# A change to a kernel

A Trainium2 kernel in raw Bass. Each change is traced through the code before it is run; then its result is given, and at the end why.

## The inputs

From the reference program:

~~~python
kernel_name = 'mk_decoder_preln_d2_seqx_r8_6e50c3'
~~~

The reference program's inputs, by name, type and shape:

~~~text
x: float32 [2, 256, 512]
ctx_4096: float32 [2, 512, 512]
L0_attn_wq: float32 [512, 512]
L0_attn_wk: float32 [512, 16]
L0_attn_wv: float32 [512, 16]
L0_attn_wo: float32 [512, 512]
L0_xattn_x1_scale: float32 [1]
L0_xattn_x1_zp: float32 [1]
L0_xattn_x2_scale: float32 [1]
L0_xattn_x2_zp: float32 [1]
L0_ffn_W_base: float32 [512, 512]
L0_ffn_b_base: float32 [512]
L0_ffn_W_router: float32 [8, 512]
L0_ffn_A: float32 [8, 16, 512]
L0_ffn_B: float32 [8, 512, 16]
L1_attn_wq: float32 [512, 512]
L1_attn_bq: float32 [512]
L1_attn_wk: float32 [512, 512]
L1_attn_bk: float32 [512]
L1_attn_wv: float32 [512, 512]
L1_attn_bv: float32 [512]
L1_attn_wl: float32 [512, 512]
L1_attn_bl: float32 [512]
L1_xattn_Wq: float32 [1536, 512]
L1_xattn_Wk: float32 [384, 512]
L1_xattn_Wv: float32 [384, 512]
L1_xattn_Wo: float32 [512, 1536]
L1_ffn_W_org: float32 [512, 512]
L1_ffn_lora_down: float32 [8, 512, 64]
L1_ffn_lora_up: float32 [8, 64, 512]
L1_ffn_lora_keys: float32 [8, 128]
L1_ffn_Wq: float32 [128, 512]
~~~

## The kernel

This version passes the check below. Parts that the changes do not touch are left out, as marked.

~~~python
from contextlib import ExitStack
import math
import concourse.bass as bass
from concourse import mybir
F32 = mybir.dt.float32
F32R = mybir.dt.float32r
BF16 = mybir.dt.bfloat16
ALU = mybir.AluOpType
ACT = mybir.ActivationFunctionType
AX = mybir.AxisListType.X
D = 512
B = 2
T = 256
P = 128
NI = T // P
C = D // P
NH, HD = 32, 16
NG = P // 4
KV, GQ, XD = 4, 4, 96
CTX = 512
SX = CTX + T
E0, R0 = 8, 16
E1, R1 = 8, 64
EPS = 1e-5
BIG = 2.0 ** 100
ROUND = 12582912.0
PAIRS1 = [(0, 0), (0, 1), (0, 2), (1, 0), (1, 1), (2, 0)]
ROWS1 = 4 + 16 * len(PAIRS1)
SX_SCALE = 1.0 / math.sqrt(XD)
ITEMS = [("wq0", 4, 512, 0), ("wkv0", 4, 32, 1), ("ctxn0", 4, 512, None), ("ctxn1", 4, 512, None), ("wo0", 4, 512, 2),
# ... lines 31 to 35 left out
LOW_ON_VECTOR = ("wq0", "wk1")
ITEM = {name: k for k, (name, _, _, _) in enumerate(ITEMS)}
SCHEDULE = [("norm", 0, 0), ("turn", 0, 0), ("w", "wq0"), ("norm", 0, 1), ("w", "wkv0"), ("consts",), ("qkv0", 0), ("turn", 0, 1), ("qkv0", 1),
# ... lines 39 to 47 left out
UNITS4 = [(kv, b) for kv in range(KV) for b in range(B)]
# ... lines 49 to 75 left out
def program(nc, dram, out, counts, schedule):
    found, total, sems = {}, {}, {}
    ctx = ExitStack()
    def semaphore(kind):
        if kind not in sems:
            sems[kind] = ctx.enter_context(nc.semaphore(kind))
        return sems[kind]
    def ev(kind, *key, by=1):
        total[kind] = total.get(kind, 0) + by
        found[(kind, *key)] = total[kind]
        return semaphore(kind), by
    def on(kind, *key):
        return semaphore(kind), counts.get((kind, *key), 1)
    def so_far(kind):
        return semaphore(kind), total[kind]
    place, banks_of = {}, {}
    def bank(pe, ring, key, *drains):
        n = banks_of.get(id(ring), 0)
        banks_of[id(ring)] = n + 1
        tile, readers = ring[n % len(ring)]
        for reader in readers:
            pe.wait_ge(*on(*reader))
        readers[:] = drains
        place[key] = tile
        return tile
    with ctx:
        def sb(name, shape, dt=F32):
            return ctx.enter_context(nc.sbuf_tensor(name, shape, dt))
        X = sb("X", [P, B * NI, D])
        H = sb("H", [P, NI, D])
        HH = sb("HH", [P, B, C, T], F32R)
        HL = sb("HL", [P, B, C, T], F32R)
        STK = sb("STK", [P, 16384], F32R)
        STAGE = [sb(f"stage{n}", [P, 2048]) for n in range(2)]
        WH = [sb(f"WH{n}", [P, 2048], F32R) for n in range(3)]
        WL = [sb(f"WL{n}", [P, 2048], F32R) for n in range(3)]
        PT = [sb(f"PT{n}", [P, 1536]) for n in range(2)]
        VX = sb("VX", [P, 5184])
        SG = sb("SG", [P, 2048], F32R)
        ON = sb("ON", [P, 1024])
# ... lines 116 to 118 left out
        MT = sb("MT", [NH, T], F32R)
        MX = sb("MX", [P, B, NI, NH])
        DIAG = sb("DIAG", [P, 2, 512], BF16)
# ... lines 122 to 143 left out
        ringA = [(ctx.enter_context(nc.psum_tensor(f"psA{n}", [P, 512], F32)), []) for n in range(5)]
        ringB = [(ctx.enter_context(nc.psum_tensor(f"psB{n}", [P, 512], F32)), []) for n in range(3)]
        def q2n(b):
            return VX[:, b * 1024:(b + 1) * 1024].bitcast(BF16).rearrange("p (c n) -> p c n", c=C)
        def corr(b):
            return VX[:, 2048 + b * 512:2560 + b * 512]
        bias0 = VX[:, 3072:3584]
        def q1t(b):
            return VX[:, 3584 + b * 512:4096 + b * 512].bitcast(BF16).rearrange("p (c t) -> p c t", c=C)
        q1n = VX[:, 4608:5120].bitcast(BF16).rearrange("p (i n) -> p i n", i=NI)
        VP = VX[:, 0:NG * 17].rearrange("p (g d) -> p g d", d=17)
        OTS = VX[:, 1088:1088 + 4096].rearrange("p (h t) -> p h t", t=P)
        def vx(b):
            return VX[:, b * 2328:(b + 1) * 2328].rearrange("p (s k d) -> p s k d", s=6, k=KV)
        def qs0(b):
            return STK[:, b * 8192:(b + 1) * 8192].rearrange("p (h t) -> p h t", h=NH)
        def st1(u, what):
            o = (u % 3) * 8192 + what * 4096
            return STK[:, :].bitcast(BF16)[:, o:o + 4096].rearrange("p (h t) -> p h t", h=NH)
        def group(u, what, rows, g):
            o = (u % 3) * 8192 + what * 4096 + g
            return STK[:, :].bitcast(BF16)[rows, o:o + 32 * 127 + 1:32]
        v1 = STK[0:HD, 12288:16384].bitcast(F32)
        def kx(b, half):
            o = b * 6144 + half * 3072
            return STK[:, o:o + 3072].rearrange("p (k s) -> p k s", k=KV)
        def qx(n, half):
            o = 12288 + (n % 2) * 2048 + half * 1024
            return STK[:, o:o + 1024].rearrange("p (h t) -> p h t", h=GQ)
        sg4 = SG[:, :].rearrange("p (s m t) -> p s m t", s=2, m=C)
# ... lines 174 to 176 left out
        def sent0(g):
            return ON[g % 2 * 32:g % 2 * 32 + 2 * HD, :].rearrange("p (h t) -> p h t", h=4)
        def item(name):
            _, r, c, slot = ITEMS[ITEM[name]]
            return tuple(w[slot][:, 0:r * c].rearrange("p (r c) -> p r c", r=r) for w in (WH, WL))
        def plain(ap):
            return ap.bitcast(F32)
        last_use = {"wq0": ("p_v0", 1), "wkv0": ("p_v0", 1), "wo0": ("p_y", "out0", 1, 1), "wbase": ("p_y", "ffn0", 1, 1),
                    "wexp": ("p_g0", 1), "wexpb": ("p_y", "ffn0", 1, 1), "wq1": ("p_q1", 1, 0, 1), "wk1": ("p_q1", 1, 1, 1),
                    "wv1": ("p_q1", 1, 2, 1), "wxk": ("p_kx", "kvlat", 1, 3), "wxv": ("p_vx", "kvlat", 1, 1),
                    "ctxt0": ("p_vx", "kvctx", 0, 3), "ctxt1": ("p_vx", "kvctx", 1, 3)}
        for kv in range(KV):
            last_use[f"wxq{kv}"] = ("p_q4", kv, 1, 1)
            last_use[f"wxo{kv}"] = ("p_y", "out4", kv, 1, 1)
        scratch0 = nc.dram_tensor("scratch0", (B, 2, D, T), F32, kind="Internal").ap()
        scratch1 = nc.dram_tensor("scratch1", (B, 2, 3, NI, HD, NH // C, C * P), BF16, kind="Internal").ap()
        scratch1v = nc.dram_tensor("scratch1v", (B, NI, HD, NH // C, C * P), F32, kind="Internal").ap()
        scratch3 = nc.dram_tensor("scratch3", (B, 2, D, T), F32, kind="Internal").ap()
        scratch2 = nc.dram_tensor("scratch2", (B * NI, D, P), F32, kind="Internal").ap()
# ... lines 196 to 204 left out
        def _(pe):
            def split_mm(o, sh, sl, mh, ml, first, last):
                pe.matmul(o, sh, mh, start=first, stop=False)
                pe.matmul(o, sh, ml, start=False, stop=False)
                return pe.matmul(o, sl, mh, start=False, stop=last)
# ... lines 210 to 224 left out
            def scores1(pe, u, g4):
                if g4 == 0:
                    pe.wait_ge(*on(f"d_l1_{u % 3}", u))
                t = bank(pe, ringA, ("s1", u, g4), ("m1", u, g4))
                for j in range(4):
                    g = 4 * g4 + j
                    last = pe.matmul(t[:, j * P:(j + 1) * P], group(u, 0, slice(0, 4 + HD), g), group(u, 1, slice(0, 4 + HD), g), start=True, stop=True)
                last.then_inc(*ev("p_s1", u, g4))
            def turn1(pe, u):
                pe.wait_ge(*on("d_v1", u))
                t = bank(pe, ringA, ("v1", u), ("vp", u))
                for g in range(NG):
                    last = pe.transpose(t[:, g * HD:(g + 1) * HD], v1[:, g:g + 32 * 127 + 1:32], ident[0:HD, 0:HD])
                last.then_inc(*ev("p_v1", u))
            def scores4(pe, kv, b, n):
                i, h, j = n // 8, n // 2 % 4, n % 2
                if n == 0:
                    pe.wait_ge(*on("q4_low", kv, b, 1))
                    pe.wait_ge(*on("kx_low", "kvlat", b, KV - 1))
                t = bank(pe, ringA, ("s4", kv, b, n), ("m4", kv, b, n))
                pe.matmul(t[:, 0:384], qx(2 * kv + b, 0)[0:XD, h, i * P:(i + 1) * P], kx(b, 0)[0:XD, kv, j * 384:(j + 1) * 384],
                          start=True, stop=True).then_inc(*ev("p_s4", kv, b, n))
            def values0(pe, b, g):
                pt = PT[g % 2]
                pe.wait_ge(*on("e0", b, g, 2))
                for j in range(2):
                    t = bank(pe, ringB, ("o0", b, g, j), ("on0", b, g, j))
                    tv = t[0:2 * HD, :].rearrange("p (h q) -> p h q", h=2)
                    late = pt[:, 1024 + j * T:1024 + (j + 1) * T].rearrange("p (h q) -> p h q", h=2)
                    pe.matmul(t[0:2 * HD, :], V0[:, b, 0, :], pt[:, j * 512:(j + 1) * 512], start=True, stop=False, skip_group_check=True)
                    pe.matmul(tv[:, :, P:T], V0[:, b, 1, :], late, start=False, stop=True, skip_group_check=True).then_inc(*ev("p_o0", b, g, j))
            pe.wait_ge(*on("ident"))
            for step in schedule:
# ... lines 258 to 442 left out
                elif what in ("kvctx", "kvlat"):
# ... lines 444 to 448 left out
                    else:
                        pe.wait_ge(*on("h_low", 4, b, NI - 1))
                        xh, xl = HH[:, b, :, :], HL[:, b, :, :]
                        n, tiles = T, 2
                    pe.wait_ge(*on("split", "wxk"))
                    wh, wl = item("wxk")
                    for kv in range(KV):
                        t = bank(pe, ringA, (what, b, kv), ("kx_low", what, b, kv))
                        for c in range(C):
                            last = split_mm(t[0:XD, 0:n], wh[:, c, kv * XD:(kv + 1) * XD], wl[:, c, kv * XD:(kv + 1) * XD],
                                            xh[:, c, :], xl[:, c, :], c == 0, c == C - 1)
                        last.then_inc(*ev("p_kx", what, b, kv))
                    pe.wait_ge(*on("split", "wxv"))
                    wh, wl = item("wxv")
                    for st in range(tiles):
                        t = bank(pe, ringA, (what, "v", b, st), ("vx", what, b, st))
                        for c in range(C):
                            last = split_mm(t[:, 0:KV * XD], xh[:, c, st * P:(st + 1) * P], xl[:, c, st * P:(st + 1) * P],
                                            wh[:, c, :], wl[:, c, :], c == 0, c == C - 1)
                        last.then_inc(*ev("p_vx", what, b, st))
                elif what == "q4":
                    kv, b, j = k
                    pe.wait_ge(*on("split", f"wxq{kv}"))
                    pe.wait_ge(*on("h_low", 4, b, NI - 1))
                    wh, wl = item(f"wxq{kv}")
                    t = bank(pe, ringA, ("q4", kv, b, j), ("q4_low", kv, b, j))
                    for h in range(2):
                        f = (2 * j + h) * XD
                        for c in range(C):
                            last = split_mm(t[0:XD, h * T:(h + 1) * T], wh[:, c, f:f + XD], wl[:, c, f:f + XD],
                                            HH[:, b, c, :], HL[:, b, c, :], c == 0, c == C - 1)
                    last.then_inc(*ev("p_q4", kv, b, j))
                elif what == "smax4":
# ... lines 482 to 489 left out
                elif what == "att4":
                    kv, b, other, h0, h1 = k
                    n = 2 * kv + b
                    if h0 == 0:
                        pe.wait_ge(*on("d_m4", kv, b))
                        pe.wait_ge(*on("vx", "kvlat", b, 1))
                        pe.wait_ge(*on("kx_ones"))
                        for i in range(NI):
                            bank(pe, ringB, ("o4", kv, b, i), ("on4", kv, b, i))
                    def values4(h):
                        pt = PT[h % 2][:, :].rearrange("p (s q) -> p s q", q=T)
                        pe.wait_ge(*on("e4", kv, b, h, 2))
                        for i in range(NI):
                            for st in range(6):
                                last = pe.matmul(place[("o4", kv, b, i)][:, h * (XD + 1):(h + 1) * (XD + 1)], pt[:, st, i * P:(i + 1) * P], vx(b)[:, st, kv, :],
                                                 start=st == 0, stop=st == 5)
                        last.then_inc(*ev("p_o4", kv, b, h))
                    for h in range(h0, h1):
                        for s2 in range(3):
                            t = bank(pe, ringA, ("t4", kv, b, h, s2), ("e4", kv, b, h, s2))
                            for j in range(2):
                                o = t[:, j * T:(j + 1) * T]
                                ks = slice((2 * s2 + j) * P, (2 * s2 + j + 1) * P)
                                pe.matmul(o, kx(b, 0)[0:XD + 1, kv, ks], qx(n, 0)[0:XD + 1, h, :], start=True, stop=False)
                                pe.matmul(o, kx(b, 0)[0:XD, kv, ks], qx(n, 1)[0:XD, h, :], start=False, stop=False)
                                last = pe.matmul(o, kx(b, 1)[0:XD, kv, ks], qx(n, 0)[0:XD, h, :], start=False, stop=True)
                            last.then_inc(*ev("p_t4", kv, b, h, s2))
                            if other:
                                scores4(pe, *other, 4 * h + s2)
                        if other:
                            scores4(pe, *other, 4 * h + 3)
                        if h >= 1:
                            values4(h - 1)
                    if h1 == GQ:
                        values4(GQ - 1)
                elif what == "turn4":
                    kv, b = k
                    for i in range(NI):
# ... lines 528 to 587 left out
        def _(act):
            def turned1(act, u):
                act.wait_ge(*on("p_v1", u))
                if u:
                    act.wait_ge(*on("p_o1", u - 1, 7))
                act.wait_ge(*on("vp_ones"))
                act.activation(VP[:, :, 0:HD], place[("v1", u)][:, :].rearrange("p (g d) -> p g d", d=HD), ACT.Copy).then_inc(*ev("vp", u))
            def high0(act, b, c):
                act.wait_ge(*on("p_v0", b))
                act.wait_ge(*on("normed0", b, c))
                act.activation(HH[:, b, c, :], on0, ACT.Copy).then_inc(*ev("ot0_high", b, c))
            def outs1(act, u, g4):
                act.wait_ge(*on("p_o1", u, g4))
                if g4 == 0 and u:
                    act.wait_ge(*on("d_o1", u - 1))
                act.activation(OTS[0:17, :, :].rearrange("p h (j g) -> p g h j", j=4)[:, 4 * g4:4 * g4 + 4, :, :],
                               place[("o1", u, g4)][0:17, :].rearrange("p (g h j) -> p g h j", g=4, h=NH), ACT.Copy).then_inc(*ev("ots", u, g4))
            for step in schedule:
# ... lines 606 to 680 left out
                elif what == "att1":
                    u, other = k
                    for g4 in range(NG // 4):
# ... lines 684 to 690 left out
                        act.activation(PT[g4 // 3 % 2][:, g4 % 3 * 512:(g4 % 3 + 1) * 512], place[("t1", u, g4)][:, :], ACT.Exp,
                                       scale=0.25).then_inc(*ev("e1", u, g4))
                        if g4 >= 2:
                            outs1(act, u, g4 - 2)
# ... lines 695 to 698 left out
                elif what in ("kvctx", "kvlat"):
                    b, = k
                    s0, n = (0, CTX) if what == "kvctx" else (CTX, T)
                    for kv in range(KV):
                        act.wait_ge(*on("p_kx", what, b, kv))
                        act.activation(kx(b, 0)[0:XD, kv, s0:s0 + n], place[(what, b, kv)][0:XD, 0:n], ACT.Copy).then_inc(*ev("kx_high", what, b, kv))
                    for st in range(n // P):
                        act.wait_ge(*on("p_vx", what, b, st))
                        act.wait_ge(*on("vx_ones"))
                        act.activation(vx(b)[:, s0 // P + st, :, 0:XD], place[(what, "v", b, st)][:, 0:KV * XD].rearrange("p (k d) -> p k d", k=KV),
                                       ACT.Copy).then_inc(*ev("vx", what, b, st))
                elif what == "q4":
                    kv, b, j = k
                    n = 2 * kv + b
                    act.wait_ge(*on("p_q4", kv, b, j))
                    if n >= 2:
                        act.wait_ge(*on("p_t4", (n - 2) // 2, n % 2, GQ - 1, 2))
                    act.activation(qx(n, 0)[0:XD, 2 * j:2 * j + 2, :], place[("q4", kv, b, j)][0:XD, :].rearrange("p (h t) -> p h t", h=2),
                                   ACT.Copy).then_inc(*ev("q4_high", kv, b, j))
                elif what == "mrow4":
                    kv, b = k
                    act.wait_ge(*on("p_mr4", kv, b))
                    if kv or b:
                        act.wait_ge(*on("d_m4", *UNITS4[2 * kv + b - 1]))
                    act.activation(MT[0:8, 0:P], place[("mr4", kv, b)][0:8, 0:P], ACT.Copy, scale=-1.0).then_inc(*ev("mrow4", kv, b))
                elif what == "att4":
                    kv, b, other, h0, h1 = k
                    for h in range(h0, h1):
                        if h >= 2:
                            act.wait_ge(*on("p_o4", kv, b, h - 2))
                        elif kv or b:
                            act.wait_ge(*on("p_o4", *UNITS4[2 * kv + b - 1], h + 2))
                        for s2 in range(3):
                            act.wait_ge(*on("p_t4", kv, b, h, s2))
                            act.activation(PT[h % 2][:, s2 * 512:(s2 + 1) * 512], place[("t4", kv, b, h, s2)][:, :], ACT.Exp,
                                           scale=SX_SCALE).then_inc(*ev("e4", kv, b, h, s2))
                elif what == "turn4":
                    kv, b = k
                    for i in range(NI):
                        act.wait_ge(*on("p_ot4", kv, b, i))
                        if kv or b:
                            act.wait_ge(*on("p_y", "out4", *UNITS4[2 * kv + b - 1], i))
                        act.activation(sg3[:, 0, :, i * P:(i + 1) * P], place[("ot4", kv, b, i)][:, 0:384].rearrange("p (c t) -> p c t", c=3),
                                       ACT.Copy).then_inc(*ev("ot4_high", kv, b, i))
                elif what == "ffn1a":
                    b, = k
# ... lines 745 to 749 left out
                    for mp in range(2):
                        act.wait_ge(*on("p_dn", b, mp))
                        act.wait_ge(*on("cc", b))
                        for j in range(2):
                            m = 2 * mp + j
                            act.activation(sg4[:, 0, m, :], place[("dn", b, mp)][:, j * T:(j + 1) * T], ACT.Copy,
                                           scale=small[:, 44 + m:45 + m]).then_inc(*ev("dn_high", b, m))
        @block.vector
        def _(dve):
            def link(ins):
                ins.then_inc(*ev("v_step"))
                dve.wait_ge(semaphore("v_step"), total["v_step"])
            def maxima0(dve, b, n):
                i, g = (0, n) if n < 8 else (1, n - 8)
                per = 4 // (i + 1)
                dve.wait_ge(*on("p_s0", b, n))
                dve.tensor_reduce(MX[:, b, i, g * per:(g + 1) * per], place[("s0", b, n)][:, :].rearrange("p (h k) -> p h k", h=per),
                                  AX, ALU.max).then_inc(*ev("m0", b, n))
            def normed0(dve, b, c):
                dve.wait_ge(*on(f"d_ot0_{c}", b))
                if b or c:
                    dve.wait_ge(*so_far("normed0"))
                    dve.wait_ge(*so_far("ot0_low"))
                link(dve.reciprocal(rsum0, sum0[:, c, :]))
                dve.tensor_tensor(out=on0, in0=ot0[:, c, :], in1=rsum0, op=ALU.mult).then_inc(*ev("normed0", b, c))
            def low0(dve, b, c):
                dve.wait_ge(*on("ot0_high", b, c))
                low(HL[:, b, c, :], on0, HH[:, b, c, :], ("ot0_low", b, c))
            def maxima1(dve, u, g4):
                dve.wait_ge(*on("p_s1", u, g4))
                dve.tensor_reduce(mx1[:, (u % 2) * 32 + 4 * g4:(u % 2) * 32 + 4 * g4 + 4], place[("s1", u, g4)][:, :].rearrange("p (g k) -> p g k", g=4),
                                  AX, ALU.max).then_inc(*ev("m1", u, g4))
            def maxima4(dve, kv, b, n0, n1):
                if n0 == 0 and (kv or b):
                    dve.wait_ge(*on("p_mr4", *UNITS4[2 * kv + b - 1]))
                for n in range(n0, n1):
                    dve.wait_ge(*on("p_s4", kv, b, n))
                    dve.tensor_reduce(small[:, n:n + 1], place[("s4", kv, b, n)][:, 0:384], AX, ALU.max).then_inc(*ev("m4", kv, b, n))
                if n1 == 16:
                    dve.wait_ge(*on("m4", kv, b, 15))
                    dve.tensor_reduce(small[:, 16:24], small[:, 0:16].rearrange("p (g j) -> p g j", j=2), AX, ALU.max).then_inc(*ev("m4s", kv, b))
            mx1 = MX[:, :, :, :].rearrange("p b i h -> p (b i h)")
            def low(o, t, high, key):
                dve.tensor_tensor(out=o, in0=t, in1=plain(high), op=ALU.subtract).then_inc(*ev(*key))
# ... lines 794 to 805 left out
            for step in schedule:
# ... lines 807 to 875 left out
                    def copied(g):
                        for j in range(2):
                            dve.wait_ge(*on("p_o0", b, g, j))
                            if b or g >= 2:
                                dve.wait_ge(*on(f"d_on{g % 2}", *((b, g - 2) if g >= 2 else (b - 1, NH // 4 - 2 + g))))
                            dve.tensor_copy(sent0(g)[:, 2 * j:2 * j + 2, :], place[("o0", b, g, j)][0:2 * HD, :].rearrange("p (h t) -> p h t", h=2)
                                            ).then_inc(*ev("on0", b, g, j))
# ... lines 883 to 982 left out
                    def projected(n):
                        for mp in range(2):
                            dve.wait_ge(*on("p_q1", b, n, mp))
                            dve.tensor_tensor(out=proj1[n][:, 2 * mp:2 * mp + 2, :, :], in0=place[("q1", b, n, mp)][:, :].rearrange("p (m i t) -> p m i t", m=2, i=NI),
                                              in1=biases[:, n, 2 * mp:2 * mp + 2].unsqueeze(2).unsqueeze(3).broadcast_to([P, 2, NI, P]), op=ALU.add
                                              ).then_inc(*ev("qkv1", b, n, mp))
                    def split3(n):
                        dve.wait_ge(*on("part_high", b, n))
                        dve.tensor_tensor(out=flat1[n], in0=flat1[n], in1=parts1[:, n, 0, :], op=ALU.subtract).then_inc(*ev("rest", b, n))
                        dve.wait_ge(*on("part_mid", b, n))
                        dve.tensor_tensor(out=parts1[:, n, 2, :], in0=flat1[n], in1=parts1[:, n, 1, :], op=ALU.subtract).then_inc(*ev("part_low", b, n))
# ... lines 994 to 1003 left out
                    def diag(u, g4):
                        if g4 >= 2:
                            dve.wait_ge(*on("p_t1", u, g4 - 2))
                        elif u:
                            dve.wait_ge(*on("p_t1", u - 1, 6 + g4))
                        m = mx1[:, (u % 2) * 32 + 4 * g4:(u % 2) * 32 + 4 * g4 + 4]
                        dve.tensor_tensor(out=DIAG[:, g4 % 2, :].rearrange("p (g k) -> p g k", g=4), in0=negid[:, :].unsqueeze(1).broadcast_to([P, 4, P]),
                                          in1=m.unsqueeze(2).broadcast_to([P, 4, P]), op=ALU.mult).then_inc(*ev("diag", u, g4))
# ... lines 1012 to 1037 left out
                elif what in ("kvctx", "kvlat"):
                    b, = k
                    s0, n = (0, CTX) if what == "kvctx" else (CTX, T)
                    for kv in range(KV):
                        dve.wait_ge(*on("kx_high", what, b, kv))
                        low(kx(b, 1)[0:XD, kv, s0:s0 + n], place[(what, b, kv)][0:XD, 0:n], kx(b, 0)[0:XD, kv, s0:s0 + n], ("kx_low", what, b, kv))
                    if what == "kvctx" and b == 0:
                        dve.wait_ge(*on("d_w2", 3))
                        dve.wait_ge(*on("d_o1", 3))
                        dve.memset(vx(0)[:, :, :, XD:XD + 1], 1.0)
                        dve.memset(vx(1)[:, :, :, XD:XD + 1], 1.0).then_inc(*ev("vx_ones"))
                elif what == "q4":
                    kv, b, j = k
                    n = 2 * kv + b
                    dve.wait_ge(*on("q4_high", kv, b, j))
                    low(qx(n, 1)[0:XD, 2 * j:2 * j + 2, :], place[("q4", kv, b, j)][0:XD, :].rearrange("p (h t) -> p h t", h=2),
                        qx(n, 0)[0:XD, 2 * j:2 * j + 2, :], ("q4_low", kv, b, j))
                elif what == "smax4":
                    maxima4(dve, *k, 0, 16)
                elif what == "att4":
                    kv, b, other, h0, h1 = k
                    if other:
                        maxima4(dve, *other, 4 * h0, 4 * h1)
                    for i in range(NI if h1 == GQ else 0):
                        dve.wait_ge(*on("p_o4", kv, b, GQ - 1))
                        tv = place[("o4", kv, b, i)][:, 0:GQ * (XD + 1)].rearrange("p (h d) -> p h d", h=GQ)
                        if kv or b or i:
                            dve.wait_ge(*so_far("on4"))
                        link(dve.reciprocal(rden[:, 4 * i:4 * i + 4], tv[:, :, XD]))
                        if kv or b:
                            dve.wait_ge(*on("p_ot4", *UNITS4[2 * kv + b - 1], i))
                        dve.tensor_tensor(out=ON[:, i * 384:(i + 1) * 384].rearrange("p (h d) -> p h d", h=GQ), in0=tv[:, :, 0:XD],
                                          in1=rden[:, 4 * i:4 * i + 4].unsqueeze(2).broadcast_to([P, GQ, XD]), op=ALU.mult).then_inc(*ev("on4", kv, b, i))
                elif what == "turn4":
                    kv, b = k
# ... lines 1073 to 1112 left out
        def _(pool):
            def load(n):
                if n >= len(ITEMS):
                    return
                name, r, c, _ = ITEMS[n]
                if n >= 2:
                    before, _, _, slot = ITEMS[n - 2]
                    pool.wait_ge(*(on("q2", int(before[-1])) if slot is None else on("split_v" if before in LOW_ON_VECTOR else "split", before)))
                pool.dma_start(STAGE[n % 2][:, 0:r * c].rearrange("p (r c) -> p r c", r=r),
                               dram[name].rearrange("(r p) c -> p r c", p=P)).then_inc(*ev(f"d_stage{n % 2}", name, by=16))
# ... lines 1123 to 1131 left out
            for step in schedule:
# ... lines 1133 to 1168 left out
                elif what == "kvlat" and k[0] == 1:
                    pool.wait_ge(*on("p_t1", 3, NG // 4 - 1))
                    pool.wait_ge(*so_far("rstd"))
                    pool.wait_ge(*on("consts"))
                    for b in range(B):
                        pool.memset(plain(kx(b, 0)[XD:XD + 1, :, :]), 1.0).then_inc(*ev("kx_ones"))
                        pool.wait_ge(*so_far("kx_ones"))
                elif what == "norm":
# ... lines 1177 to 1180 left out
        def _(sp):
            sp.dma_start(X[:, 0:2, :], dram["x"][0:T, :].rearrange("(i p) d -> p i d", p=P)).then_inc(*ev("d_x0", by=16))
            sp.dma_start(sc[:, 0:4], dram["scales"].partition_broadcast(P)).then_inc(*ev("d_sc", by=16))
            sp.dma_start(X[:, 2:4, :], dram["x"][T:2 * T, :].rearrange("(i p) d -> p i d", p=P)).then_inc(*ev("d_x1", by=16))
            sp.dma_start(biases[:, :, :], dram["biases1"]).then_inc(*ev("d_biases", by=16))
            sp.dma_start(bias0, dram["bias0"].partition_broadcast(P)).then_inc(*ev("d_bias0", by=16))
            sp.dma_start(keys_t[:, :], dram["keys"]).then_inc(*ev("d_mix", by=16))
            sp.dma_start(wqx[:, :, :], dram["wqx"].rearrange("(c p) k -> p c k", p=P)).then_inc(*ev("d_mix", by=16))
            for step in schedule:
                what, *k = step
# ... lines 1191 to 1261 left out
                elif what == "loadv":
# ... lines 1263 to 1265 left out
                    if u:
                        sp.wait_ge(*on("p_v1", u - 1))
                    sp.dma_start(v1, scratch1v[b, i, :, :, :].rearrange("d h f -> d (h f)")).then_inc(*ev("d_v1", u, by=16))
                elif what == "att1":
                    u, other = k
# ... lines 1271 to 1275 left out
                    for m in range(C):
                        sp.dma_start(scratch2[u, m * P:(m + 1) * P, :].rearrange("(h d) t -> d h t", d=HD),
                                     OTS[0:HD, :, :].rearrange("p (h m) t -> p m h t", m=C)[:, m, :, :]).then_inc(*ev("d_w2", u, by=16))
                    sp.dma_start(ON[0:NH, 512:512 + P], OTS[HD:HD + 1, :, :]).then_inc(*ev("d_o1", u, by=16))
                    sp.wait_ge(*on("d_w2", u))
                    sp.dma_start(ON[:, 0:512].rearrange("p (m t) -> p m t", m=C), scratch2[u, 0:D, :].rearrange("(m p) t -> p m t", p=P)
                                 ).then_inc(*ev("d_o1", u, by=16))
                    sp.wait_ge(*on("d_o1", u))
                elif what == "mrow4":
                    kv, b = k
                    sp.wait_ge(*on("mrow4", kv, b))
                    for i in range(NI):
                        sp.dma_start(plain(qx(2 * kv + b, 0)[XD:XD + 1, :, i * P:(i + 1) * P]), plain(MT[i * 4:(i + 1) * 4, 0:P])
                                     ).then_inc(*ev("d_m4", kv, b, by=16))
                    sp.wait_ge(*on("d_m4", kv, b))
                elif what == "ffn1b":
                    b, = k
                    for i in range(NI):
                        sp.wait_ge(*on("x", "ffn1", b, i))
                        sp.dma_start(out[b * T + i * P:b * T + (i + 1) * P, :], X[:, 2 * b + i, :]).then_inc(*ev("d_out", by=16))
            if schedule[-1][0] != "ffn1b":
                sp.wait_ge(*on("finished"))
                sp.dma_start(out.rearrange("(i p) d -> p i d", p=P), X[:, :, :]).then_inc(*ev("d_out", by=16))
            sp.wait_ge(*on("d_out"))
    return found
def kernel(**inputs):
    import numpy as np
    import concourse.bacc as bacc
    from concourse.bass_utils import run_bass_kernel_spmd as run
    a = {k: np.asarray(v) for k, v in inputs.items()}
    t = {
        "x": a["x"].reshape(B * T, D), "wq0": a["L0_attn_wq"], "wo0": a["L0_attn_wo"],
        "wkv0": np.concatenate([a["L0_attn_wk"], a["L0_attn_wv"]], axis=1),
        "ctxn0": a["ctx_4096"][0], "ctxn1": a["ctx_4096"][1], "ctxt0": a["ctx_4096"][0].T, "ctxt1": a["ctx_4096"][1].T,
        "scales": np.concatenate([a[f"L0_xattn_{n}"] for n in ("x1_scale", "x1_zp", "x2_scale", "x2_zp")]),
        "wbase": a["L0_ffn_W_base"].T, "bias0": a["L0_ffn_b_base"],
        "wexp": np.concatenate([a["L0_ffn_A"].reshape(E0 * R0, D).T, a["L0_ffn_W_router"].T], axis=1),
        "wexpb": a["L0_ffn_B"].transpose(0, 2, 1).reshape(E0 * R0, D),
        "wq1": a["L1_attn_wq"].T, "wk1": a["L1_attn_wk"].T, "wv1": a["L1_attn_wv"].T,
        "biases1": np.stack([a[f"L1_attn_b{n}"].reshape(C, P).T for n in "qkv"], axis=1),
        "wxk": a["L1_xattn_Wk"].T, "wxv": a["L1_xattn_Wv"].T,
        "worg": a["L1_ffn_W_org"].T, "wdown": a["L1_ffn_lora_down"].transpose(1, 0, 2).reshape(D, E1 * R1),
        "wup": a["L1_ffn_lora_up"].reshape(E1 * R1, D), "keys": a["L1_ffn_lora_keys"].T, "wqx": a["L1_ffn_Wq"].T,
    }
    for kv in range(KV):
        t[f"wxq{kv}"] = a["L1_xattn_Wq"].T[:, kv * GQ * XD:(kv + 1) * GQ * XD]
        t[f"wxo{kv}"] = a["L1_xattn_Wo"].T[kv * GQ * XD:(kv + 1) * GQ * XD, :]
    arrays = {f"in_{k}": np.ascontiguousarray(v) for k, v in t.items()}
    def build(counts):
        nc = bacc.Bacc("TRN2", target_bir_lowering=False, num_devices=1, dynamic_dma_scratch_size=8192)
        dram = {k: nc.dram_tensor(f"in_{k}", arrays[f"in_{k}"].shape, mybir.dt.from_np(arrays[f"in_{k}"].dtype), kind="ExternalInput").ap() for k in t}
        out = nc.dram_tensor("out_0", (B * T, D), F32, kind="ExternalOutput").ap()
        return nc, program(nc, dram, out, counts, SCHEDULE)
    _, counts = build({})
    nc, _ = build(counts)
    got = run(nc, [arrays], core_ids=[0]).results[0]["out_0"]
    return got.reshape(B, T, D)
~~~

## The check

Each version is built for the chip and then run in the instruction-level simulator with its race detector on. The run must end, and the outputs must be finite and agree with the reference within bounds. A version can fail by a data race, a semaphore race, a deadlock, NaN or inf, wrong values, a read of memory that it has not written, or a refusal by the build. The simulator fills memory that was never written with NaN and refuses most reads of bytes that still belong to an earlier tile.

## Change 1, to the kernel above

~~~diff
--- before.py
+++ after.py
@@ -167,6 +167,9 @@
         def kx(b, half):
             o = b * 6144 + half * 3072
             return STK[:, o:o + 3072].rearrange("p (k s) -> p k s", k=KV)
+        LAG4 = 2
+        def slot4(st):
+            return PT[st // 3][:, st % 3 * 512:(st % 3 + 1) * 512].rearrange("p (h q) -> p h q", h=2)
         def qx(n, half):
             o = 12288 + (n % 2) * 2048 + half * 1024
             return STK[:, o:o + 1024].rearrange("p (h t) -> p h t", h=GQ)
@@ -183,7 +186,7 @@
             return ap.bitcast(F32)
         last_use = {"wq0": ("p_v0", 1), "wkv0": ("p_v0", 1), "wo0": ("p_y", "out0", 1, 1), "wbase": ("p_y", "ffn0", 1, 1),
                     "wexp": ("p_g0", 1), "wexpb": ("p_y", "ffn0", 1, 1), "wq1": ("p_q1", 1, 0, 1), "wk1": ("p_q1", 1, 1, 1),
-                    "wv1": ("p_q1", 1, 2, 1), "wxk": ("p_kx", "kvlat", 1, 3), "wxv": ("p_vx", "kvlat", 1, 1),
+                    "wv1": ("p_q1", 1, 2, 1), "wxk": ("p_kx", "kvlat", 1, 2), "wxv": ("p_vx", "kvlat", 1, 1),
                     "ctxt0": ("p_vx", "kvctx", 0, 3), "ctxt1": ("p_vx", "kvctx", 1, 3)}
         for kv in range(KV):
             last_use[f"wxq{kv}"] = ("p_q4", kv, 1, 1)
@@ -240,7 +243,11 @@
                 i, h, j = n // 8, n // 2 % 4, n % 2
                 if n == 0:
                     pe.wait_ge(*on("q4_low", kv, b, 1))
-                    pe.wait_ge(*on("kx_low", "kvlat", b, KV - 1))
+                    pe.wait_ge(*on("kx_low", "kvlat", b, 2))
+                    if kv == KV - 1:
+                        pe.wait_ge(*on("d_kxp", "kvlat", 1))
+                if n == 6:
+                    pe.wait_ge(*on("d_q4p", kv, b))
                 t = bank(pe, ringA, ("s4", kv, b, n), ("m4", kv, b, n))
                 pe.matmul(t[:, 0:384], qx(2 * kv + b, 0)[0:XD, h, i * P:(i + 1) * P], kx(b, 0)[0:XD, kv, j * 384:(j + 1) * 384],
                           start=True, stop=True).then_inc(*ev("p_s4", kv, b, n))
@@ -452,12 +459,12 @@
                         n, tiles = T, 2
                     pe.wait_ge(*on("split", "wxk"))
                     wh, wl = item("wxk")
-                    for kv in range(KV):
-                        t = bank(pe, ringA, (what, b, kv), ("kx_low", what, b, kv))
+                    for m in range(3):
+                        t = bank(pe, ringA, (what, b, m), ("kx_low", what, b, m))
                         for c in range(C):
-                            last = split_mm(t[0:XD, 0:n], wh[:, c, kv * XD:(kv + 1) * XD], wl[:, c, kv * XD:(kv + 1) * XD],
+                            last = split_mm(t[:, 0:n], wh[:, c, m * P:(m + 1) * P], wl[:, c, m * P:(m + 1) * P],
                                             xh[:, c, :], xl[:, c, :], c == 0, c == C - 1)
-                        last.then_inc(*ev("p_kx", what, b, kv))
+                        last.then_inc(*ev("p_kx", what, b, m))
                     pe.wait_ge(*on("split", "wxv"))
                     wh, wl = item("wxv")
                     for st in range(tiles):
@@ -472,10 +479,9 @@
                     pe.wait_ge(*on("h_low", 4, b, NI - 1))
                     wh, wl = item(f"wxq{kv}")
                     t = bank(pe, ringA, ("q4", kv, b, j), ("q4_low", kv, b, j))
-                    for h in range(2):
-                        f = (2 * j + h) * XD
+                    for m in ((0, 1), (2,))[j]:
                         for c in range(C):
-                            last = split_mm(t[0:XD, h * T:(h + 1) * T], wh[:, c, f:f + XD], wl[:, c, f:f + XD],
+                            last = split_mm(t[:, m % 2 * T:(m % 2 + 1) * T], wh[:, c, m * P:(m + 1) * P], wl[:, c, m * P:(m + 1) * P],
                                             HH[:, b, c, :], HL[:, b, c, :], c == 0, c == C - 1)
                     last.then_inc(*ev("p_q4", kv, b, j))
                 elif what == "smax4":
@@ -496,32 +502,32 @@
                         pe.wait_ge(*on("kx_ones"))
                         for i in range(NI):
                             bank(pe, ringB, ("o4", kv, b, i), ("on4", kv, b, i))
-                    def values4(h):
-                        pt = PT[h % 2][:, :].rearrange("p (s q) -> p s q", q=T)
-                        pe.wait_ge(*on("e4", kv, b, h, 2))
+                    def values4(s):
+                        hp, st = divmod(s, 6)
+                        pt = slot4(st)
+                        pe.wait_ge(*on("e4", kv, b, s))
                         for i in range(NI):
-                            for st in range(6):
-                                last = pe.matmul(place[("o4", kv, b, i)][:, h * (XD + 1):(h + 1) * (XD + 1)], pt[:, st, i * P:(i + 1) * P], vx(b)[:, st, kv, :],
-                                                 start=st == 0, stop=st == 5)
-                        last.then_inc(*ev("p_o4", kv, b, h))
-                    for h in range(h0, h1):
-                        for s2 in range(3):
-                            t = bank(pe, ringA, ("t4", kv, b, h, s2), ("e4", kv, b, h, s2))
                             for j in range(2):
-                                o = t[:, j * T:(j + 1) * T]
-                                ks = slice((2 * s2 + j) * P, (2 * s2 + j + 1) * P)
-                                pe.matmul(o, kx(b, 0)[0:XD + 1, kv, ks], qx(n, 0)[0:XD + 1, h, :], start=True, stop=False)
-                                pe.matmul(o, kx(b, 0)[0:XD, kv, ks], qx(n, 1)[0:XD, h, :], start=False, stop=False)
-                                last = pe.matmul(o, kx(b, 1)[0:XD, kv, ks], qx(n, 0)[0:XD, h, :], start=False, stop=True)
-                            last.then_inc(*ev("p_t4", kv, b, h, s2))
-                            if other:
-                                scores4(pe, *other, 4 * h + s2)
+                                h = 2 * hp + j
+                                last = pe.matmul(place[("o4", kv, b, i)][:, h * (XD + 1):(h + 1) * (XD + 1)], pt[:, j, i * P:(i + 1) * P], vx(b)[:, st, kv, :],
+                                                 start=s == 0 and j == 0, stop=st == 5, skip_group_check=True)
+                        last.then_inc(*ev("p_o4", kv, b, s))
+                    for s in range(3 * h0, 3 * h1):
+                        hp, st = divmod(s, 6)
+                        ks = slice(st * P, (st + 1) * P)
+                        t = bank(pe, ringA, ("t4", kv, b, s), ("e4", kv, b, s))
+                        o = t[:, :].rearrange("p (h q) -> p h q", h=2)
+                        pe.matmul(o, kx(b, 0)[0:XD + 1, kv, ks], qx(n, 0)[0:XD + 1, 2 * hp:2 * hp + 2, :], start=True, stop=False)
+                        pe.matmul(o, kx(b, 0)[0:XD, kv, ks], qx(n, 1)[0:XD, 2 * hp:2 * hp + 2, :], start=False, stop=False)
+                        pe.matmul(o, kx(b, 1)[0:XD, kv, ks], qx(n, 0)[0:XD, 2 * hp:2 * hp + 2, :], start=False, stop=True).then_inc(*ev("p_t4", kv, b, s))
                         if other:
-                            scores4(pe, *other, 4 * h + 3)
-                        if h >= 1:
-                            values4(h - 1)
+                            for m in range((4 * s + 2) // 3, (4 * s + 6) // 3):
+                                scores4(pe, *other, m)
+                        if s >= LAG4:
+                            values4(s - LAG4)
                     if h1 == GQ:
-                        values4(GQ - 1)
+                        for s in range(12 - LAG4, 12):
+                            values4(s)
                 elif what == "turn4":
                     kv, b = k
                     for i in range(NI):
@@ -699,9 +705,9 @@
                 elif what in ("kvctx", "kvlat"):
                     b, = k
                     s0, n = (0, CTX) if what == "kvctx" else (CTX, T)
-                    for kv in range(KV):
-                        act.wait_ge(*on("p_kx", what, b, kv))
-                        act.activation(kx(b, 0)[0:XD, kv, s0:s0 + n], place[(what, b, kv)][0:XD, 0:n], ACT.Copy).then_inc(*ev("kx_high", what, b, kv))
+                    for m in range(3):
+                        act.wait_ge(*on("p_kx", what, b, m))
+                        act.activation(kx(b, 0)[:, m, s0:s0 + n], place[(what, b, m)][:, 0:n], ACT.Copy).then_inc(*ev("kx_high", what, b, m))
                     for st in range(n // P):
                         act.wait_ge(*on("p_vx", what, b, st))
                         act.wait_ge(*on("vx_ones"))
@@ -712,8 +718,9 @@
                     n = 2 * kv + b
                     act.wait_ge(*on("p_q4", kv, b, j))
                     if n >= 2:
-                        act.wait_ge(*on("p_t4", (n - 2) // 2, n % 2, GQ - 1, 2))
-                    act.activation(qx(n, 0)[0:XD, 2 * j:2 * j + 2, :], place[("q4", kv, b, j)][0:XD, :].rearrange("p (h t) -> p h t", h=2),
+                        act.wait_ge(*on("p_t4", (n - 2) // 2, n % 2, 11))
+                    w = 2 - j
+                    act.activation(qx(n, 0)[:, 2 * j:2 * j + w, :], place[("q4", kv, b, j)][:, 0:w * T].rearrange("p (h t) -> p h t", h=w),
                                    ACT.Copy).then_inc(*ev("q4_high", kv, b, j))
                 elif what == "mrow4":
                     kv, b = k
@@ -723,15 +730,14 @@
                     act.activation(MT[0:8, 0:P], place[("mr4", kv, b)][0:8, 0:P], ACT.Copy, scale=-1.0).then_inc(*ev("mrow4", kv, b))
                 elif what == "att4":
                     kv, b, other, h0, h1 = k
-                    for h in range(h0, h1):
-                        if h >= 2:
-                            act.wait_ge(*on("p_o4", kv, b, h - 2))
+                    for s in range(3 * h0, 3 * h1):
+                        if s >= 6:
+                            act.wait_ge(*on("p_o4", kv, b, s - 6))
                         elif kv or b:
-                            act.wait_ge(*on("p_o4", *UNITS4[2 * kv + b - 1], h + 2))
-                        for s2 in range(3):
-                            act.wait_ge(*on("p_t4", kv, b, h, s2))
-                            act.activation(PT[h % 2][:, s2 * 512:(s2 + 1) * 512], place[("t4", kv, b, h, s2)][:, :], ACT.Exp,
-                                           scale=SX_SCALE).then_inc(*ev("e4", kv, b, h, s2))
+                            act.wait_ge(*on("p_o4", *UNITS4[2 * kv + b - 1], s + 6))
+                        act.wait_ge(*on("p_t4", kv, b, s))
+                        act.activation(slot4(s % 6), place[("t4", kv, b, s)][:, :].rearrange("p (h q) -> p h q", h=2), ACT.Exp,
+                                       scale=SX_SCALE).then_inc(*ev("e4", kv, b, s))
                 elif what == "turn4":
                     kv, b = k
                     for i in range(NI):
@@ -1038,9 +1044,9 @@
                 elif what in ("kvctx", "kvlat"):
                     b, = k
                     s0, n = (0, CTX) if what == "kvctx" else (CTX, T)
-                    for kv in range(KV):
-                        dve.wait_ge(*on("kx_high", what, b, kv))
-                        low(kx(b, 1)[0:XD, kv, s0:s0 + n], place[(what, b, kv)][0:XD, 0:n], kx(b, 0)[0:XD, kv, s0:s0 + n], ("kx_low", what, b, kv))
+                    for m in range(3):
+                        dve.wait_ge(*on("kx_high", what, b, m))
+                        low(kx(b, 1)[:, m, s0:s0 + n], place[(what, b, m)][:, 0:n], kx(b, 0)[:, m, s0:s0 + n], ("kx_low", what, b, m))
                     if what == "kvctx" and b == 0:
                         dve.wait_ge(*on("d_w2", 3))
                         dve.wait_ge(*on("d_o1", 3))
@@ -1050,8 +1056,9 @@
                     kv, b, j = k
                     n = 2 * kv + b
                     dve.wait_ge(*on("q4_high", kv, b, j))
-                    low(qx(n, 1)[0:XD, 2 * j:2 * j + 2, :], place[("q4", kv, b, j)][0:XD, :].rearrange("p (h t) -> p h t", h=2),
-                        qx(n, 0)[0:XD, 2 * j:2 * j + 2, :], ("q4_low", kv, b, j))
+                    w = 2 - j
+                    low(qx(n, 1)[:, 2 * j:2 * j + w, :], place[("q4", kv, b, j)][:, 0:w * T].rearrange("p (h t) -> p h t", h=w),
+                        qx(n, 0)[:, 2 * j:2 * j + w, :], ("q4_low", kv, b, j))
                 elif what == "smax4":
                     maxima4(dve, *k, 0, 16)
                 elif what == "att4":
@@ -1059,7 +1066,7 @@
                     if other:
                         maxima4(dve, *other, 4 * h0, 4 * h1)
                     for i in range(NI if h1 == GQ else 0):
-                        dve.wait_ge(*on("p_o4", kv, b, GQ - 1))
+                        dve.wait_ge(*on("p_o4", kv, b, 11))
                         tv = place[("o4", kv, b, i)][:, 0:GQ * (XD + 1)].rearrange("p (h d) -> p h d", h=GQ)
                         if kv or b or i:
                             dve.wait_ge(*so_far("on4"))
@@ -1170,6 +1177,7 @@
                     pool.wait_ge(*on("p_t1", 3, NG // 4 - 1))
                     pool.wait_ge(*so_far("rstd"))
                     pool.wait_ge(*on("consts"))
+                    pool.wait_ge(*on("d_kxp", "kvlat", 1))
                     for b in range(B):
                         pool.memset(plain(kx(b, 0)[XD:XD + 1, :, :]), 1.0).then_inc(*ev("kx_ones"))
                         pool.wait_ge(*so_far("kx_ones"))
@@ -1281,6 +1289,20 @@
                     sp.dma_start(ON[:, 0:512].rearrange("p (m t) -> p m t", m=C), scratch2[u, 0:D, :].rearrange("(m p) t -> p m t", p=P)
                                  ).then_inc(*ev("d_o1", u, by=16))
                     sp.wait_ge(*on("d_o1", u))
+                elif what in ("kvctx", "kvlat"):
+                    b, = k
+                    s0, n = (0, CTX) if what == "kvctx" else (CTX, T)
+                    both = STK[:, b * 6144:(b + 1) * 6144].rearrange("p (s k t) -> p s k t", s=2, k=KV)
+                    for m in range(3):
+                        sp.wait_ge(*on("kx_low", what, b, m))
+                        sp.dma_start(plain(both[32 * m:32 * m + 32, :, KV - 1, s0:s0 + n]), plain(both[XD:P, :, m, s0:s0 + n])).then_inc(*ev("d_kxp", what, b, by=16))
+                elif what == "q4" and k[2] == 1:
+                    kv, b, _ = k
+                    o = 12288 + b * 2048
+                    both = STK[:, o:o + 2048].rearrange("p (s h t) -> p s h t", s=2, h=GQ)
+                    for m in range(3):
+                        sp.wait_ge(*on("q4_low", kv, b, m // 2))
+                        sp.dma_start(plain(both[32 * m:32 * m + 32, :, GQ - 1, :]), plain(both[XD:P, :, m, :])).then_inc(*ev("d_q4p", kv, b, by=16))
                 elif what == "mrow4":
                     kv, b = k
                     sp.wait_ge(*on("mrow4", kv, b))
@@ -1300,6 +1322,9 @@
     return found
 def kernel(**inputs):
     import numpy as np
+    def packed(w):
+        heads = w.reshape(D, 4, XD)
+        return np.concatenate([np.concatenate([heads[:, m], heads[:, 3, 32 * m:32 * m + 32]], axis=1) for m in range(3)], axis=1)
     import concourse.bacc as bacc
     from concourse.bass_utils import run_bass_kernel_spmd as run
     a = {k: np.asarray(v) for k, v in inputs.items()}
@@ -1313,12 +1338,12 @@
         "wexpb": a["L0_ffn_B"].transpose(0, 2, 1).reshape(E0 * R0, D),
         "wq1": a["L1_attn_wq"].T, "wk1": a["L1_attn_wk"].T, "wv1": a["L1_attn_wv"].T,
         "biases1": np.stack([a[f"L1_attn_b{n}"].reshape(C, P).T for n in "qkv"], axis=1),
-        "wxk": a["L1_xattn_Wk"].T, "wxv": a["L1_xattn_Wv"].T,
+        "wxk": packed(a["L1_xattn_Wk"].T), "wxv": a["L1_xattn_Wv"].T,
         "worg": a["L1_ffn_W_org"].T, "wdown": a["L1_ffn_lora_down"].transpose(1, 0, 2).reshape(D, E1 * R1),
         "wup": a["L1_ffn_lora_up"].reshape(E1 * R1, D), "keys": a["L1_ffn_lora_keys"].T, "wqx": a["L1_ffn_Wq"].T,
     }
     for kv in range(KV):
-        t[f"wxq{kv}"] = a["L1_xattn_Wq"].T[:, kv * GQ * XD:(kv + 1) * GQ * XD]
+        t[f"wxq{kv}"] = packed(a["L1_xattn_Wq"].T[:, kv * GQ * XD:(kv + 1) * GQ * XD])
         t[f"wxo{kv}"] = a["L1_xattn_Wo"].T[kv * GQ * XD:(kv + 1) * GQ * XD, :]
     arrays = {f"in_{k}": np.ascontiguousarray(v) for k, v in t.items()}
     def build(counts):
~~~

### Trace

1. The hunks, in order:
- `LAG4` and `slot4(st)` are new, and cut `PT[0..1]` into six 512-wide slots.
- `last_use["wxk"]` now names `("p_kx","kvlat",1,2)`.
- `scores4` waits for `kx_low` key 2, for `d_kxp` when kv is 3, and for `d_q4p` at n = 6.
- PE `kvctx/kvlat` makes three 128-row projections; PE `q4` makes two tiles and then one.
- PE `att4` takes 12 steps s, each with two heads and one key block. `values4` starts the bank once.
- ACT and DVE copy 128 rows for `kx` and `qx`. ACT `att4` goes by s. DVE waits for `p_o4` 11.
- Pool waits for `d_kxp` before the ones memset.
- SP gets `kvctx/kvlat` and `q4` DMAs on `d_kxp` and `d_q4p`.
- The host function `packed` reorders `wxk` and `wxq`.

2. Packing. `heads = w.reshape(D, 4, XD)`; block m is 96 columns of head m and then columns 32m..32m+31 of head 3, so 3 × 128 = 384, the old width. Projection m has head m in rows 0..95 and dims 32m..32m+31 of head 3 in rows 96..127. The SP DMA copies `both[XD:P, :, m, ...]` to `both[32*m:32*m+32, :, KV - 1, ...]`. For m = 0, 1, 2 this fills rows 0..31, 32..63 and 64..95, so head 3 is whole. `both` has s of stride 3072 and k of stride 768, as `kx(b, half)` does; the qx view has strides 1024 and 256, as `qx` does. Both halves move, [32, 2, n] on each side. Source and destination lie in different partitions and different k.

3. q4 tiles. j = 0 takes m = 0, 1 at columns 0..255 and 256..511; j = 1 takes m = 2 at `m % 2 * T` = 0. ACT has w = 2 and then 1: `qx[:, 0:2]`, then `qx[:, 2:3]` from `[:, 0:T]`. The shapes agree. SP waits for `q4_low` with `m // 2` = 0, 0, 1, which are those tiles.

4. Does the wider write hit live bytes of STK? `kx` covers 0..12287 and now rows 96..127, where `st1` held up to ROWS1 = 100 rows. ACT writes only after `p_kx`. Rows 0..95 of the same columns already belonged to `st1`, so the old write needed the same ordering against the last layer-1 matmuls: PE is in order, and its `kvctx` follows them. The row-96 memset keeps `p_t1` 3.

5. Row 96 of `kx`. ACT/DVE write it for k = 0..2, the DMA reads it, and Pool's memset sets it to 1.0. Pool waits `on("d_kxp", "kvlat", 1)`. If kvlat 1 is the last of the four steps, that total is 12 DMAs × 16 = 192, the final value, which no partial set can reach. SP issues each DMA after `kx_low`, so the memset follows all writes and reads. The schedule lines are left out; the memset for both b at kvlat 1 shows it as the closing step. PE's `kx_ones` wait in `att4` is for the second increment.

6. Row 96 of `qx`. `mrow4` writes -max there while the `d_q4p` DMA reads it as head-3 data. Is the read finished? `mrow4` on SP waits for ACT's `mrow4`, which waits for `p_mr4`, behind the maxima of scores n = 0..15; PE passed `d_q4p` at n = 6 before those of n ≥ 6. The DMA write therefore comes later, and it covers all four heads' row 96.

7. Head 3 in scores. h = n // 2 % 4 is 3 first at n = 6, and `if n == 6` holds the wait; n = 14, 15 come later on the same queue. kv = 3 waits for `d_kxp` at n = 0. In `att4`, the products with head 3 and kv = 3 come after that unit's scores on PE, so both halves have landed.

8. `d_q4p` as a semaphore. The waits are 48, 96, ..., 384, and SP has no wait of its own after the three DMAs. DMA completions count up together, so unit n+1's increments must not overlap unit n's. For n ≥ 2, ACT's `q4` waits for `p_t4` 11 of unit n-2, so step q4(n) lies after att4(n-2) in the schedule. During att4(n-2), PE runs the scores of unit n-1 when that is `other`, and waits there for `d_q4p` of n-1. PE's q4(n) comes next, then `q4_low`, then SP. That orders every pair from n = 2 on. Between units 0 and 1 it needs the first `smax4` to precede q4(0,1); those lines are left out, and this stays the one open place.

9. Reuse of qx slot n % 2. ACT's and DVE's writes follow `p_t4` 11 of n-2, and the DMA into head 3 follows `q4_low`. PE's earlier `d_q4p` wait also puts the old DMA reads before that. The chain holds.

10. `att4` loops. s = 0: scores m in range(0, 2); s = 1: m = 2; s = 2: m = 3; s = 6: m = 8; s = 11: m = 15. All 16 come once, and `4*h0` matches the DVE range at a split. `values4(s-2)` runs for s = 2..11, giving 0..9, then 10 and 11. At a split with h0 = 2, s = 6 calls `values4(4)`, with no gap.

11. PT slots. ACT s writes slot s % 6. For s = 7 it waits for `p_o4` 1, the reader of slot 1; for s = 1 of the next unit, `p_o4` 7 of the one before. `slot4(5)` ends at 1536. For a deadlock: `e4` of s needs `p_o4` of s-6, which PE issues at step s-4; at step s PE waits for `e4` of s-2 and for banks about five allocations back in ring A. No cycle forms.

12. PSUM bits in `o4`. Four regions of 97 columns lie in one bank for each i. Start is set at s = 0, j = 0 only. The Trainium skill's PSUM page says that this clears the whole bank's bits over the written quadrants, and that a later matmul without it overwrites where bits are clear. So h = 1 at s = 0 overwrites, and h = 2, 3 at s = 6 find their columns still clear and overwrite. Later blocks add. Nothing restarts the bank in the unit, since it is held until `on4`. `skip_group_check=True` is already used in `values0`.

13. Operands. The scores product is [128, 2, 256], 512 fp32, one bank; the moving operand is 97 or 96 rows × 512. `low` reads PSUM as in0 and SBUF as in1, so there is one PSUM input. ACT's output to PT is 3-D on both sides. The DMAs touch SBUF only, through `plain`, with values already rounded by ACT and DVE.

14. Stale keys. `counts.get(..., 1)` would quietly weaken a wait on a dropped key. Among printed lines, `p_t4`, `e4`, `p_o4`, `p_kx` and `kx_low` all carry the new keys: DVE uses 11, `last_use` 2. Lines left out (PE turn4, DVE turn4 onwards) could not be searched.

15. SP and Pool blocking. SP's new waits name steps at the same or an earlier schedule position, and later SP work belongs to later steps. Pool's added wait needs kvlat 1, whose weight splits PE already required.

16. Weighing. Indices, layout, PSUM bits and slot reuse agree. The riskiest new access is the head-3 copy out of rows 96..127 beside the row-96 writers; `pe.wait_ge(*on("d_q4p", kv, b))` and Pool's `d_kxp` wait close it. The remaining risk is a semaphore race on `d_q4p` between units 0 and 1, or a stale key in unseen lines. The forecast is a pass.

Verdict before the run: it passes the check (chance of passing: 76 in 100).

### Result

The version passed the check. It also gave the right result on a Trainium2 chip.

## Why change 1 passed

A near version failed with a semaphore race:

~~~text
SemaphoreRace: Pool (I-7097) waits for semaphore $178 d_kxp >= 1, which can be met by SP (I-7403) (incremented it to 16) and also by SP (I-7419) (incremented it to 144): on hardware the wait may pass after either.
~~~

From that version to this one:

~~~diff
--- before.py
+++ after.py
@@ -246,5 +246,5 @@
                     pe.wait_ge(*on("kx_low", "kvlat", b, 2))
                     if kv == KV - 1:
-                        pe.wait_ge(*on("d_kxp"))
+                        pe.wait_ge(*on("d_kxp", "kvlat", 1))
                 if n == 6:
                     pe.wait_ge(*on("d_q4p", kv, b))
@@ -1178,5 +1178,5 @@
                     pool.wait_ge(*so_far("rstd"))
                     pool.wait_ge(*on("consts"))
-                    pool.wait_ge(*on("d_kxp"))
+                    pool.wait_ge(*on("d_kxp", "kvlat", 1))
                     for b in range(B):
                         pool.memset(plain(kx(b, 0)[XD:XD + 1, :, :]), 1.0).then_inc(*ev("kx_ones"))
~~~

The place that could most easily break is row 96 of `kx`. ACT and DVE now write rows 96..127 of `kx(b, half)[:, m, ...]`, SP copies `both[XD:P, :, m, ...]` out of them, and Pool then sets row `XD` to 1.0 for `kx_ones`. Pool must therefore follow every copy.

`pool.wait_ge(*on("d_kxp", "kvlat", 1))` does this. Each `ev("d_kxp", what, b, by=16)` adds 16, and three copies in each of four steps make 192. With `kvlat` 1 last in the schedule (its line is left out), the recorded value is that full total, which no smaller set of copies can reach.

The near version wrote `on("d_kxp")`. No `ev` records a key without `what, b`, so `counts.get((kind, *key), 1)` returned 1. The message shows just that: Pool waits `d_kxp >= 1`, met by an SP increment to 16 and also by one to 144. The wait could pass with most copies still to come. PE's wait for `kv == KV - 1` had the same short key; the message names only Pool's.

The rule of full counts comes from the DMA skill page; the default of 1 comes from the code.

The trace in hindsight. Step 5 decided it: 12 DMAs × 16 = 192, "the final value, which no partial set can reach". Step 14 saw that `counts.get(..., 1)` weakens a wait on a missing key, which is the near version's fault.

Step 10 has a slip: at s = 6 the range is (8, 10), so m is 8 and 9, not 8 alone; its claim that all 16 come once holds.

Step 8 is true where it says that "SP has no wait of its own after the three DMAs": the printed branch has none on `d_q4p`. Before the DMAs of unit n+1, SP waits for `q4_low`, but the order against unit n rested on unseen schedule lines. The pass settles that doubt for the checker, and the chip run gave the right result.

Steps 4, 5 and 15 also leaned on schedule lines left out, and step 14 on unsearched lines; the pass finds no stale key that matters.

To carry over. When a change adds a wait through a lookup with a default, check that its full key is one that some increment records, and that the value found is a running total of that semaphore which takes in all DMAs whose bytes the waiter then overwrites or reads, and which no other set of increments can reach before the wait passes.
